# A change to a kernel

A Trainium2 kernel in raw Bass. Each change is traced through the code before it is run; then its result is given, and at the end why.

## The inputs

From the reference program:

~~~python
kernel_name = 'mk_adj_preln_d2_adj_512_130db9'
_drawn_inputs = setup_inputs
def setup_inputs(seed: int = 0):
    np.random.seed(seed)
    _w = jnp.asarray
    def _rec_inputs():
        import jax
        import jax.numpy as jnp
        _gk = jax.random.key(seed)
        x = 7.22e-05 + 1 * jax.random.normal(jax.random.fold_in(_gk, 1), (64, 256, 512), jnp.float32)
        _a = jax.random.bernoulli(jax.random.fold_in(_gk, 2), 0.125, (64, 256, 256))
        _a = jnp.logical_or(_a, jnp.swapaxes(_a, -1, -2))
        _a = jnp.logical_or(_a, jnp.eye(256, dtype=bool))
        _af = _a.astype(jnp.float32)
        _af = _af * jax.random.uniform(jax.random.fold_in(_gk, 3), (64, 256, 256), jnp.float32, 0.05, 1)
        adj = _af
        return x, adj
    x, adj = _rec_inputs()
    def _L0_gnn_setup():
        import jax, jax.numpy as jnp
        import numpy as np
        B, N, D = (8, 2048, 512)
        key = jax.random.key(seed)
        ks = jax.random.split(key, 8)
        scale = 0.5 / np.sqrt(D)
        x = jax.random.normal(ks[0], (B, N, D), dtype=jnp.float32)
        adj = jax.random.uniform(ks[1], (B, N, N), dtype=jnp.float32)
        Wq_w = jax.random.normal(ks[2], (D, D), dtype=jnp.float32) * scale
        Wk_w = jax.random.normal(ks[3], (D, D), dtype=jnp.float32) * scale
        Wv_w = jax.random.normal(ks[4], (D, D), dtype=jnp.float32) * scale
        Wq_b = jnp.zeros((D,), dtype=jnp.float32)
        Wk_b = jnp.zeros((D,), dtype=jnp.float32)
        Wv_b = jnp.zeros((D,), dtype=jnp.float32)
        return {'x': x, 'adj': adj, 'Wq_w': Wq_w, 'Wq_b': Wq_b, 'Wk_w': Wk_w, 'Wk_b': Wk_b, 'Wv_w': Wv_w, 'Wv_b': Wv_b}
    _L0_gnn_all = _L0_gnn_setup()
    _L0_gnn_in = {k: v for k, v in _L0_gnn_all.items() if k in ('Wq_w', 'Wq_b', 'Wk_w', 'Wk_b', 'Wv_w', 'Wv_b', )}
    del _L0_gnn_all
    def _L1_gnn_setup():
        import jax, jax.numpy as jnp
        import numpy as np
        EPS = 1e-06
        key = jax.random.key(seed)
        k1, k2, k3 = jax.random.split(key, 3)
        B, N, F, O = (8, 4096, 512, 512)
        x = jax.random.normal(k1, (B, N, F), dtype=jnp.float32)
        adj = jax.random.uniform(k2, (B, N, N), dtype=jnp.float32)
        W = jax.random.normal(k3, (O, 2 * F), dtype=jnp.float32) * (1.0 / np.sqrt(2 * F))
        return {'x': x, 'adj': adj, 'W': W}
    _L1_gnn_all = _L1_gnn_setup()
    _L1_gnn_in = {k: v for k, v in _L1_gnn_all.items() if k in ('W', )}
    del _L1_gnn_all
    return {
        "x": x,
        "adj": adj,
        "L0_gnn_Wq_w": _L0_gnn_in["Wq_w"],
        "L0_gnn_Wq_b": _L0_gnn_in["Wq_b"],
        "L0_gnn_Wk_w": _L0_gnn_in["Wk_w"],
        "L0_gnn_Wk_b": _L0_gnn_in["Wk_b"],
        "L0_gnn_Wv_w": _L0_gnn_in["Wv_w"],
        "L0_gnn_Wv_b": _L0_gnn_in["Wv_b"],
        "L1_gnn_W": _L1_gnn_in["W"],
    }
def setup_inputs(seed=0):
    import zlib
    import numpy as np
    out = dict(_drawn_inputs(seed))
    spreads = {'L0_gnn_Wq_b': (0.0, 0.1), 'L0_gnn_Wk_b': (0.0, 0.1), 'L0_gnn_Wv_b': (0.0, 0.1)}
    factors = {}
    for name, (base, spread) in spreads.items():
        noise = np.random.default_rng([zlib.crc32(name.encode()), seed]).standard_normal(out[name].shape)
        drawn = base * np.exp(spread * noise) if base else spread * noise
        out[name] = jnp.asarray(drawn.astype(out[name].dtype))
    for name, factor in factors.items():
        out[name] = (out[name] * factor).astype(out[name].dtype)
    return out
~~~

## The kernel

This version passes the check below. Parts that the changes do not touch are left out, as marked.

~~~python
from contextlib import ExitStack
import concourse.bass as bass
from concourse import mybir
F32 = mybir.dt.float32
F32R = mybir.dt.float32r
I32 = mybir.dt.int32
ALU = mybir.AluOpType
ACT = mybir.ActivationFunctionType
AX_X = mybir.AxisListType.X
P = 128
LN_EPS = 1e-5
DEG_EPS = 1e-6
Q = 32
A11, A12, S1, S3, S2, A22, S4 = range(1, 8)
T3, T1, T2, T4, B22, B21, B11 = range(1, 8)
PRODUCTS = (A11, A12, S1, S2, S3, A22, S4)
WEIGHTS = (B11, B21, T1, T2, T3, T4, B22)
ROUNDS = 2
PER_PAIR = len(PRODUCTS) * ROUNDS
X_BANK, Y_BANK, Z_BANK = (4, 2), (5, 6), (7, 3)
KP_BANK, V_BANK, SCORE_BANK = (5, 6, 2, 7), (3, 7, 0, 1), (0, 1)
AZ_BANK, AV_BANK, SUM_BANK = (1, 0, 4, 2), (3, 1, 0, 4), 7
LAST_AZ_BANK, LAST_AV_BANK, LAST_SUM_BANK = (1, 0, 7, 3), (5, 3, 7, 1), 6
TR_BANK, U_BANK, BIAS_BANK = (4, 5, 6, 7), 4, 0
def products_done(p, r):
    return ROUNDS * p + r + 1
def gnn_layers(nc, x, x_t, adj, adj_t, wq, bq, wk, bk, wv_t, bv, w1_t, out):
    graphs, nodes, dim = x.shape
    G = 2
    PAIRS = graphs // G
    NT = nodes // P
    T = G * NT
    DT = dim // P
    N = T * P
# ... lines 35 to 39 left out
    turned_d = nc.dram_tensor("turned_store", (2, G, P // Q, Q, P // Q, DT * NT * Q), F32, kind="Internal").ap()
    n_d = nc.dram_tensor("n_store", (2, P, DT, dim), F32, kind="Internal").ap()
    t_d = nc.dram_tensor("t_store", (2, P, DT, dim), F32, kind="Internal").ap()
    with ExitStack() as ctx:
        def sb(name, shape, dt=F32):
            return ctx.enter_context(nc.sbuf_tensor(name, shape, dt))
        def sem(name):
            return ctx.enter_context(nc.semaphore(name))
# ... lines 48 to 51 left out
        mix_h[T1], mix_l[T1] = n_h[:, 0:2, :], n_l[:, 0:2, :]
        mix_h[T2], mix_l[T2] = n_h[:, 2:4, :], n_l[:, 2:4, :]
        hT_h, hT_l = sb("hT_h", [P, DT, N], F32R), sb("hT_l", [P, DT, N], F32R)
        with nc.sbuf_tensor("g_full", [P, 2, 2, N], F32) as g_full:
            wz_raw = (g_full[:, 0], g_full[:, 1])
            u2 = (g_full[:, 0, 1, :], g_full[:, 1, 1, :])
        g_h, g_l = sb("g_h", [P, 2, N], F32R), sb("g_l", [P, 2, N], F32R)
        part_h = {A11: g_h[:, 0, :], A12: g_h[:, 1, :], S4: g_h[:, 0, :],
                  S1: hT_h[:, 0, :], S2: hT_h[:, 1, :], S3: hT_h[:, 2, :], A22: hT_h[:, 3, :]}
        part_l = {A11: g_l[:, 0, :], A12: g_l[:, 1, :], S4: g_l[:, 0, :],
                  S1: hT_l[:, 0, :], S2: hT_l[:, 1, :], S3: hT_l[:, 2, :], A22: hT_l[:, 3, :]}
        kz_h, kz_l = sb("kz_h", [P, 4, 512], F32R), sb("kz_l", [P, 4, 512], F32R)
        v_h, v_l = sb("v_h", [P, T, dim], F32R), sb("v_l", [P, T, dim], F32R)
        w_h, w_l = sb("w_h", [P, G, NT, nodes], F32R), sb("w_l", [P, G, NT, nodes], F32R)
        at_h, at_l = sb("at_h", [P, T, nodes], F32R), sb("at_l", [P, T, nodes], F32R)
        x_in = sb("x_in", [P, T, dim])
        xb = sb("xb", [P, T, dim])
        x1 = sb("x1", [P, T, dim])
        h = sb("h", [P, T, dim])
        y = sb("y", [P, dim])
        adjT = sb("adjT", [P, T, nodes])
        p0 = sb("p0", [P, ROUNDS, dim])
        p0_copy = (p0[:, 0], p0[:, 1])
        w = sb("w", [P, G, NT, nodes])
        ha1 = tuple(w[:, r, :, :].rearrange("p t n -> p (t n)") for r in range(ROUNDS))
        adj_in = w[:, :, :, :].rearrange("p g t n -> p (g t) n")
        wb_parts = w[:, :, :, :].rearrange("p g t n -> p g (t n)")
        blocks = sb("blocks", [P, Q // 8, DT, NT, Q])
        turned = sb("turned", [P, G, P // Q, DT, NT, Q])
        adj_last = blocks[:, :, :, :, :].rearrange("p j c t b -> p (j c t b)").rearrange("p (t n) -> p t n", n=nodes)
        turned_w = turned[:, :, :, :, :, :].rearrange("p g i c t b -> p (g i c t b)").rearrange("p (t o) -> p t o", o=dim)
        wh_raw = (x1[:, 0:2, :], x1[:, 2:4, :])
        mix_raw = {B11: wz_raw[0], B21: wz_raw[1], B22: wh_raw[1], T3: wb_parts, T1: wh_raw[0], T2: wh_raw[1], T4: wz_raw[1]}
        at_w = tuple(a[:, :, :].rearrange("p t n -> p (t n)").rearrange("p (k o) -> p k o", o=dim) for a in (at_h, at_l))
        kz_w = (kz_h[:, 0:2, :], kz_l[:, 0:2, :])
        ident = sb("ident", [P, P])
        diagonal = sb("diagonal", [P, P], I32)
        BLOCKS = N // Q
        block_sums = ident[:, 0:BLOCKS]
        beside = ident[0:Q, BLOCKS:5 * BLOCKS].rearrange("c (k n) -> c k n", n=BLOCKS)
        inverses = ident[0:Q, 5 * BLOCKS:7 * BLOCKS].rearrange("c (k n) -> c k n", n=BLOCKS)
        ones = sb("ones", [P, 2], F32R)
        minus_half = sb("minus_half", [P, NT])
        bv_b = sb("bv_b", [P, dim])
        u_b = sb("u_b", [P, dim])
        bq_c, bk_c = sb("bq_c", [P, DT]), sb("bk_c", [P, DT])
        kp_bias = sb("kp_bias", [P, DT])
        bqk = sb("bqk", [P, 1])
        key_bias = sb("key_bias", [P, T])
        stats = [sb(f"stats{n}", [P, T, 6]) for n in range(2)]
        mean_var = [sb(f"mean_var{n}", [P, T, 2]) for n in range(2)]
        var_eps = [sb(f"var_eps{n}", [P, T]) for n in range(2)]
        mean_sum = [sb(f"mean_sum{n}", [P, T]) for n in range(2)]
        rs = [sb(f"rs{n}", [P, 2, T]) for n in range(2)]
        half_rstd = [sb(f"half_rstd{n}", [P, T]) for n in range(2)]
        deg, deg_inv = sb("deg", [P, T]), sb("deg_inv", [P, T])
        sums, sum_inv = sb("sums", [P, T]), sb("sum_inv", [P, T])
        bank = [ctx.enter_context(nc.psum_tensor(f"bank{b}", [P, 512], F32)) for b in range(8)]
        wqk_loaded = [sem(f"wqk_loaded{o}") for o in range(DT)]
        bias_loaded, bv_loaded = sem("bias_loaded"), sem("bv_loaded")
        wv_loaded, wz_loaded, wh_loaded = sem("wv_loaded"), sem("wz_loaded"), sem("wh_loaded")
        consts, ident_zero, ident_done = sem("consts"), sem("ident_zero"), sem("ident_done")
        diagonal_done = sem("diagonal_done")
        parts_done, setup_psum = sem("parts_done"), sem("setup_psum")
        n_high, n_split = sem("n_high"), sem("n_split")
        n_stored, n_loaded = sem("n_stored"), [sem(f"n{k}_loaded") for k in range(2)]
        t_stored, t_loaded = sem("t_stored"), [sem(f"t{k + 1}_loaded") for k in range(2)]
        u_done, bias_columns_done = sem("u_done"), sem("bias_columns_done")
        wv_high, wv_split = sem("wv_high"), sem("wv_split")
        mixed, mix_high, mix_split = sem("mixed"), sem("mix_high"), sem("mix_split")
        b_high, b_split, t2_split = sem("b_high"), sem("b_split"), sem("t2_split")
        x_loaded, adj_loaded, adjT_loaded = sem("x_loaded"), sem("adj_loaded"), sem("adjT_loaded")
        h_turned, g_turned = sem("h_turned"), sem("g_turned")
        h_stored, g_stored = [sem(f"h_stored{g}") for g in range(G)], [sem(f"g_stored{g}") for g in range(G)]
        h_moved, g_moved = [sem(f"h_moved{g}") for g in range(G)], [sem(f"g_moved{g}") for g in range(G)]
        out_stored = [sem(f"out_stored{t}") for t in range(T)]
        stats_done = [sem(f"stats_done{n}") for n in range(2)]
        aggr_done = [sem(f"aggr_done{n}") for n in range(2)]
        moments_done = [sem(f"moments_done{n}") for n in range(2)]
        rstd_done = [sem(f"rstd_done{n}") for n in range(2)]
        shift_done = [sem(f"shift_done{n}") for n in range(2)]
        h_done = [sem(f"h_done{n}") for n in range(2)]
        key_bias_done, xb_done = sem("key_bias_done"), sem("xb_done")
        deg_done = sem("deg_done")
        first_psum, first_high, first_split = sem("first_psum"), sem("first_high"), sem("first_split")
        hT_high, hT_split = sem("hT_high"), sem("hT_split")
        combined, part_high, part_split = sem("combined"), sem("part_high"), sem("part_split")
        at_high, at_split = sem("at_high"), sem("at_split")
        kp_half, kp_psum, kp_high, kp_split = sem("kp_half"), sem("kp_psum"), sem("kp_high"), sem("kp_split")
        v_psum, v_high, v_split = sem("v_psum"), sem("v_high"), sem("v_split")
        p_psum, z_summed = sem("p_psum"), sem("z_summed")
        p0_copied, u2_copied, u3_copied = sem("p0_copied"), sem("u2_copied"), sem("u3_copied")
        ha1_done, ha0_done = sem("ha1_done"), sem("ha0_done")
        z_high, z_split = sem("z_high"), sem("z_split")
        score_psum, exp_done = sem("score_psum"), sem("exp_done")
        w_done, w_high, w_split, w_summed = sem("w_done"), sem("w_high"), sem("w_split"), sem("w_summed")
        sum_taken = sem("sum_taken")
        w_turned, blocks_summed, sums_beside = sem("w_turned"), sem("blocks_summed"), sem("sums_beside")
        sums_inverted, sums_spread = sem("sums_inverted"), sem("sums_spread")
        sum_psum, sum_inv_done = sem("sum_psum"), sem("sum_inv_done")
        av_psum, x1_done = sem("av_psum"), sem("x1_done")
        az_psum, y_done, x2_done = sem("az_psum"), sem("y_done"), sem("x2_done")
        rectified, last_x2 = sem("rectified"), sem("last_x2")
        def steps(engine, first_step, step, last_step, final_step):
            first_step()
            step(1)
            with engine.Fori(2, PAIRS - 1) as i:
                step(i)
            last_step(PAIRS - 1)
            final_step(PAIRS)
        def is_first(i):
            return isinstance(i, int) and i == 1
        def turned_tile(t):
            return turned[:, t // NT, :, :, t % NT, :].rearrange("p i c b -> p c i b")
        def by_blocks(transposed, t):
            return transposed[:, :, t * P:(t + 1) * P].rearrange("p c (i b) -> p c i b", b=Q)
        def quarter(g, k):
            return turned[:, g, :, 2 * k:2 * k + 2, :, :].rearrange("p i c t b -> p i (c t) b")
        def is_last(j):
            return isinstance(j, int) and j == PAIRS - 1
        def staged(j):
            place = xb[:, 0, :] if is_last(j) else y[:, :]
            return place.rearrange("p (i k b) -> p i k b", i=P // Q, b=Q)
        def part_source(j, m):
            return {A11: quarter(0, 0), A12: quarter(0, 1), A22: quarter(1, 1), S3: quarter(1, 0)}.get(m, staged(j))
        def part_blocks(part):
            return part.rearrange("p (k i b) -> p i k b", i=P // Q, b=Q)
        def split_w(engine, i, g):
            engine.wait_ge(w_high, G * i + g + 1)
            engine.tensor_tensor(w_l[:, g], w[:, g], w_h[:, g].bitcast(F32), ALU.subtract).then_inc(w_split, 1)
        def fold_w(engine, i, g):
            engine.wait_ge(w_split, G * i + g + 1)
            engine.tensor_tensor(w[:, g, 0, :], w[:, g, 0, :], w[:, g, 1, :], ALU.add).then_inc(w_summed, 1)
        block = ctx.enter_context(nc.Block())
        @block.sync
        def _(sp):
            def load_x(i):
                sp.dma_start(x_in[:, :, :], x_d[i]).then_inc(x_loaded, 16)
            def load_adjT(i):
                sp.dma_start(adjT[:, :, :], adjT_d[i]).then_inc(adjT_loaded, 16)
            def store_blocks(k, g, blocks_done, count, stored):
                sp.wait_ge(blocks_done, count)
                sp.dma_start(turned_d[k, g].rearrange("i a j n -> (i a) (j n)"),
                             blocks[:, :, :, :, :].rearrange("p j c t b -> p (j c t b)")).then_inc(stored[g], 16)
            def load_turned(k, g, moved):
                for jj in range(P // Q):
                    sp.dma_start(turned[jj * Q:(jj + 1) * Q, g].rearrange("a i c t b -> a i (c t b)"),
                                 turned_d[k, g, :, :, jj].rearrange("i a n -> a i n")).then_inc(moved[g], 16)
            def move_g(j):
                for g in range(G):
                    store_blocks(1, g, g_turned, T * j + NT * (g + 1), g_stored)
                    sp.wait_ge(g_stored[g], 16 * (j + 1))
                    load_turned(1, g, g_moved)
            def store_t(k):
                sp.wait_ge(*((mix_split, T1) if k == 0 else (t2_split, 1)))
                hi, lo = (at_w, kz_w)[k]
                sp.dma_start(t_d[0, :, 2 * k:2 * k + 2, :], hi.bitcast(F32)).then_inc(t_stored, 16)
                sp.dma_start(t_d[1, :, 2 * k:2 * k + 2, :], lo.bitcast(F32)).then_inc(t_stored, 16)
            def load_t(k):
                half = slice(2 * k, 2 * k + 2)
                sp.dma_start(n_h[:, half, :].bitcast(F32), t_d[0, :, half, :]).then_inc(t_loaded[k], 16)
                sp.dma_start(n_l[:, half, :].bitcast(F32), t_d[1, :, half, :]).then_inc(t_loaded[k], 16)
            def load_n(j, p):
                half = slice(2 * (p - 2), 2 * (p - 1))
                sp.wait_ge(p_psum, PER_PAIR * j + products_done(p, 1))
                sp.dma_start(n_h[:, half, :].bitcast(F32), n_d[0, :, half, :]).then_inc(n_loaded[p - 2], 16)
                sp.dma_start(n_l[:, half, :].bitcast(F32), n_d[1, :, half, :]).then_inc(n_loaded[p - 2], 16)
            def load_adj(i):
                sp.wait_ge(w_turned, i)
                sp.dma_start(adj_in, adj_d[i]).then_inc(adj_loaded, 16)
            def store_out(j, src):
                for t in range(T):
                    sp.wait_ge(x2_done, T * j + t + 1)
                    sp.dma_start(out_d[j, t], src[:, t, :]).then_inc(out_stored[t], 16)
            for o in range(DT):
                rows = slice(o * P, (o + 1) * P)
                sp.dma_start(x1[:, o, :], wq[rows]).then_inc(wqk_loaded[o], 16)
                sp.dma_start(xb[:, o, :], wk[rows]).then_inc(wqk_loaded[o], 16)
                if o == 0:
                    load_x(0)
                if o == 1:
                    sp.dma_start(bq_c[:, :], bq.rearrange("(t p) -> p t", p=P),
                                 allow_slow_non_contiguous=True).then_inc(bias_loaded, 16)
                    sp.dma_start(bk_c[:, :], bk.rearrange("(t p) -> p t", p=P),
                                 allow_slow_non_contiguous=True).then_inc(bias_loaded, 16)
            sp.dma_start(bv_b[:, :], bv.rearrange("(a d) -> a d", a=1).to_broadcast([P, dim])).then_inc(bv_loaded, 16)
            sp.dma_start(turned_w, wv_t.rearrange("(t p) o -> p t o", p=P)).then_inc(wv_loaded, 16)
            for k in range(2):
                sp.dma_start(wz_raw[k], w1_t[dim:2 * dim].rearrange("(t p) o -> p t o", p=P)[:, 2 * k:2 * k + 2, :]
                             ).then_inc(wz_loaded, 16)
            load_adjT(0)
            sp.wait_ge(setup_psum, DT)
            sp.wait_ge(parts_done, 2 * DT + 1)
            sp.dma_start(x1[:, :, :], w1_t[0:dim].rearrange("(t p) o -> p t o", p=P)).then_inc(wh_loaded, 16)
            sp.wait_ge(xb_done, T)
            load_x(1)
            def first_step():
                store_blocks(0, 0, h_turned, NT, h_stored)
                sp.wait_ge(h_stored[0], 16)
                load_turned(0, 0, h_moved)
                store_blocks(0, 1, h_turned, T, h_stored)
                store_t(0)
                sp.wait_ge(h_stored[1], 16)
                load_turned(0, 1, h_moved)
                store_t(1)
                sp.wait_ge(w_split, G)
                sp.dma_start(adj_in, adj_d[0]).then_inc(adj_loaded, 16)
                sp.wait_ge(n_split, DT)
                sp.dma_start(n_d[0], n_h[:, :, :].bitcast(F32)).then_inc(n_stored, 16)
                sp.dma_start(n_d[1], n_l[:, :, :].bitcast(F32)).then_inc(n_stored, 16)
                sp.wait_ge(at_split, 1)
                load_adjT(1)
            def step(i):
                j = i - 1
                if is_first(i):
                    sp.wait_ge(n_stored, 32)
                    sp.wait_ge(t_stored, 64)
                sp.wait_ge(kp_half, i + 1)
                load_t(0)
                sp.wait_ge(xb_done, T * (i + 1))
                load_x(i + 1)
                move_g(j)
                sp.wait_ge(kp_psum, DT * (i + 1))
                load_t(1)
                store_blocks(0, 0, h_turned, T * i + NT, h_stored)
                load_n(j, 2)
                load_n(j, 3)
                store_blocks(0, 1, h_turned, T * (i + 1), h_stored)
                load_turned(0, 0, h_moved)
                sp.wait_ge(h_stored[1], 16 * (i + 1))
                load_turned(0, 1, h_moved)
                store_out(j, x1)
                load_adj(i)
                sp.wait_ge(at_split, i + 1)
                load_adjT(i + 1)
            def last_step(i):
                j = i - 1
                sp.wait_ge(kp_half, i + 1)
                load_t(0)
                move_g(j)
                sp.wait_ge(kp_psum, DT * (i + 1))
                load_t(1)
                move_g(i)
                sp.dma_start(adj_last, adj_d[i]).then_inc(adj_loaded, 16)
                store_out(j, x1)
            def final_step(i):
                j = i - 1
                for t in range(T):
                    sp.wait_ge(*((last_x2, t + 1) if t < NT else (x2_done, T * j + t - NT + 1)))
                    sp.dma_start(out_d[j, t], x_in[:, t, :]).then_inc(out_stored[t], 16)
            steps(sp, first_step, step, last_step, final_step)
            for t in range(T):
                sp.wait_ge(out_stored[t], 16 * PAIRS)
        @block.gpsimd
        def _(pool):
            pool.memset(minus_half[:, :], -0.5).then_inc(consts, 1)
            pool.memset(y[:, :], 1.0).then_inc(consts, 1)
            pool.memset(ident[:, :], 0.0).then_inc(ident_zero, 1)
            pool.wait_ge(ident_zero, 1)
            pool.affine_select(out=ident[:, :], in_=ident[:, :], compare_op=ALU.not_equal, fill=1.0,
                               base=0, pattern=[[-1, P]], channel_multiplier=1).then_inc(ident_done, 1)
            pool.wait_ge(ident_done, 1)
            pool.tensor_scalar(diagonal[:, :], ident[:, :], -1.0, None, ALU.mult).then_inc(diagonal_done, 1)
            def scale_and_shift(n, i, g):
                tiles = slice(NT * g, NT * g + NT)
                pool.wait_ge(moments_done[n], 2 * (G * i + g + 1))
                pool.tensor_tensor(rs[n][:, 0, tiles], var_eps[n][:, tiles], minus_half[:, :],
                                   ALU.pow).then_inc(rstd_done[n], 1)
                pool.wait_ge(rstd_done[n], 2 * (G * i + g) + 1)
                pool.tensor_tensor(half_rstd[n][:, tiles], rs[n][:, 0, tiles], minus_half[:, :],
                                   ALU.mult).then_inc(rstd_done[n], 1)
                pool.wait_ge(rstd_done[n], 2 * (G * i + g) + 2)
                pool.tensor_tensor(rs[n][:, 1, tiles], mean_sum[n][:, tiles], half_rstd[n][:, tiles],
                                   ALU.mult).then_inc(shift_done[n], 1)
            def add_bv(i, t):
                if t == 0:
                    pool.wait_ge(x_loaded, 16 * (i + 1))
                pool.tensor_tensor(xb[:, t, :], x_in[:, t, :], bv_b[:, :], ALU.add).then_inc(xb_done, 1)
            def low_hT(i, t):
                pool.wait_ge(hT_high, T * (i - 1) + t + 1)
                pool.tensor_tensor(by_blocks(hT_l, t), turned_tile(t), by_blocks(hT_h, t).bitcast(F32),
                                   ALU.subtract).then_inc(hT_split, 1)
            def low_part(j, m):
                pool.wait_ge(part_high, 7 * j + m)
                pool.tensor_tensor(part_blocks(part_l[m]), part_source(j, m), part_blocks(part_h[m]).bitcast(F32),
                                   ALU.subtract).then_inc(part_split, 1)
            def low_mix(m):
                hi, lo = at_w if m == T1 else (mix_h[m][:, :, :], mix_l[m][:, :, :])
                pool.wait_ge(mix_high, m)
                pool.tensor_tensor(lo, mix_raw[m], hi.bitcast(F32), ALU.subtract).then_inc(mix_split, 1)
            def mix(dst, a, b):
                pool.tensor_tensor(dst, a, b, ALU.subtract).then_inc(mixed, 1)
            def low_at(i):
                pool.wait_ge(at_high, i + 1)
                pool.tensor_tensor(at_l[:, :, :], adjT[:, :, :], at_h[:, :, :].bitcast(F32),
                                   ALU.subtract).then_inc(at_split, 1)
            def begin(i):
                for t in range(T):
                    pool.wait_ge(x1_done, T * (i - 1) + t + 1)
                    add_bv(i, t)
                    if t in (1, 2):
                        scale_and_shift(1, i - 1, t - 1)
# ... lines 354 to 427 left out
        def _(pe):
# ... lines 429 to 435 left out
            def turn_first(dt):
                for t in range(T):
                    mm = pe.transpose(bank[TR_BANK[dt]][:, t * P:(t + 1) * P], h[:, t, dt * P:(dt + 1) * P], ident[:, :])
                mm.then_inc(first_psum, 1)
# ... lines 440 to 511 left out
            def v(i, t):
                if t >= 2:
                    pe.wait_ge(w_done, G * i + t - 1)
                rows = slice(t * P, (t + 1) * P)
                product(bank[V_BANK[t]][:, :], [(hT_h[:, c, rows], hT_l[:, c, rows], wv_h[:, c, :], wv_l[:, c, :])
                                                for c in range(DT)]).then_inc(v_psum, 1)
# ... lines 518 to 541 left out
            def az(j, t, dst):
                g, it = divmod(t, NT)
                rows = slice(it * P, (it + 1) * P)
                product(bank[dst][:, :],
                        [(at_h[:, c, rows], at_l[:, c, rows], kz_h[:, c, :], kz_l[:, c, :])
                         for c in range(NT * g, NT * (g + 1))]).then_inc(az_psum, 1)
# ... lines 548 to 562 left out
            def layer0(i):
                j = i - 1
                all_kp(i)
                pe.wait_ge(x1_done, T * j + 1)
                v(i, 0)
                pe.wait_ge(x1_done, T * (j + 1))
                for g in range(G):
                    scores(i, g)
                for t in range(1, T):
                    v(i, t)
            def step(i):
# ... lines 574 to 584 left out
                pe.wait_ge(part_split, 7 * j + S1)
                pe.wait_ge(t_loaded[0], 32 * (j + 1))
                pe.wait_ge(v_split, T * i + 2)
                strassen(j, 2, 0)
                strassen(j, 2, 1)
                pe.wait_ge(part_split, 7 * j + S2)
                pe.wait_ge(t_loaded[1], 32 * (j + 1))
                pe.wait_ge(p0_copied, ROUNDS * j + 1)
                strassen(j, 3, 0)
# ... lines 594 to 626 left out
            def last_step(i):
# ... lines 628 to 641 left out
                pe.wait_ge(part_split, 7 * j + S1)
                pe.wait_ge(t_loaded[0], 32 * (j + 1))
                pe.wait_ge(x1_done, T * i + 3)
                strassen(j, 2, 0)
                strassen(j, 2, 1)
                pe.wait_ge(part_split, 7 * j + S2)
                pe.wait_ge(t_loaded[1], 32 * (j + 1))
                pe.wait_ge(p0_copied, ROUNDS * j + 1)
                strassen(j, 3, 0)
# ... lines 651 to 717 left out
        def _(act):
            def high(dst, src, full, count, done):
                act.wait_ge(full, count)
                nc.scalar.activation(dst, src, ACT.Copy).then_inc(done, 1)
            def relu_norm(n, src, i, t):
                if t % NT == 0:
                    act.wait_ge(shift_done[n], G * i + t // NT + 1)
                nc.scalar.activation(h[:, t, :], src[:, t, :], ACT.Relu, bias=rs[n][:, 1, t:t + 1],
                                     scale=rs[n][:, 0, t:t + 1]).then_inc(h_done[n], 1)
            def high_hT(i, t):
                if t % NT == 0:
                    act.wait_ge(h_moved[t // NT], 64 * i)
                nc.scalar.activation(by_blocks(hT_h, t), turned_tile(t), ACT.Copy).then_inc(hT_high, 1)
            def high_mix(m):
                dst = {T1: at_w[0], T2: kz_w[0]}.get(m, mix_h[m][:, :, :])
                nc.scalar.activation(dst, mix_raw[m], ACT.Copy).then_inc(mix_high, 1)
            for t in range(T):
                relu_norm(0, x_in, 0, t)
# ... lines 736 to 741 left out
            def high_kp(i, dt):
                act.wait_ge(kp_psum, DT * i + dt + 1)
                nc.scalar.activation(kz_h[:, dt, :], bank[KP_BANK[dt]][:, :], ACT.Identity,
                                     bias=kp_bias[:, dt:dt + 1]).then_inc(kp_high, 1)
            def exp(i, g):
                act.wait_ge(score_psum, G * i + g + 1)
                for kt in range(NT):
                    keys = bank[SCORE_BANK[g]][:, kt * nodes:(kt + 1) * nodes]
                    nc.scalar.activation(keys, keys, ACT.Exp, bias=key_bias[:, NT * g + kt:NT * g + kt + 1]).then_inc(exp_done, 1)
            def high_v(i, t):
                high(v_h[:, t, :], bank[V_BANK[t]][:, :], v_psum, T * i + t + 1, v_high)
            def high_w(i, g):
                act.wait_ge(w_done, G * i + g + 1)
                nc.scalar.activation(w_h[:, g], w[:, g], ACT.Copy).then_inc(w_high, 1)
            def sums_side_by_side(i):
                act.wait_ge(blocks_summed, i)
                for k in range(P // Q):
                    nc.scalar.activation(beside[:, k, :], block_sums[k * Q:(k + 1) * Q, :], ACT.Copy).then_inc(sums_beside, 1)
            def spread_inverses(i):
                act.wait_ge(sums_inverted, 2 * i)
                for m in range(P // Q):
                    nc.scalar.activation(sum_inv[m * Q:(m + 1) * Q, :],
                                         inverses[:, 1, :].rearrange("c (t m) -> c m t", m=P // Q)[:, m, :],
                                         ACT.Copy).then_inc(sums_spread, 1)
            def high_part(j, m):
                nc.scalar.activation(part_blocks(part_h[m]), part_source(j, m), ACT.Copy).then_inc(part_high, 1)
            def copy_p0(j, r):
                act.wait_ge(p_psum, PER_PAIR * j + products_done(0, r))
                nc.scalar.activation(p0_copy[r], bank[X_BANK[r]][:, :], ACT.Copy).then_inc(p0_copied, 1)
            def copy_u3(j, r):
                act.wait_ge(p_psum, PER_PAIR * j + products_done(4, r))
                nc.scalar.activation(ha1[r], bank[X_BANK[r]][:, :], ACT.Copy).then_inc(u3_copied, 1)
            def copy_u2(j, r):
                act.wait_ge(p_psum, PER_PAIR * j + products_done(3, r))
                nc.scalar.activation(u2[r], bank[X_BANK[r]][:, :], ACT.Copy).then_inc(u2_copied, 1)
            def high_z(j, t):
                g, r = divmod(t, NT)
                if g == 0:
                    high(kz_h[:, t, :], bank[Y_BANK[r]][:, :], z_summed, ROUNDS * j + r + 1, z_high)
                else:
                    high(kz_h[:, t, :], bank[X_BANK[r]][:, :], p_psum, PER_PAIR * j + products_done(5, r), z_high)
            def high_at(i):
                nc.scalar.activation(at_h[:, :, :], adjT[:, :, :], ACT.Copy).then_inc(at_high, 1)
            def first_step():
                act.wait_ge(bias_columns_done, 2)
                high_kp(0, 0)
                high(mix_h[B22][:, :, :], mix_raw[B22], wh_loaded, 16, b_high)
                high_kp(0, 1)
                for m in (B21, B11):
                    nc.scalar.activation(mix_h[m][:, :, :], mix_raw[m], ACT.Copy).then_inc(b_high, 1)
                act.wait_ge(mixed, 1)
                high_mix(T3)
                high_kp(0, 2)
                high_kp(0, 3)
                act.wait_ge(key_bias_done, T)
                for t in range(T):
                    relu_norm(0, x_in, 1, t)
                act.wait_ge(mix_split, T3)
                for g in range(G):
                    exp(0, g)
                high_v(0, 0)
                for g in range(G):
                    high_w(0, g)
                act.wait_ge(mixed, 2)
                high_mix(T1)
                high_v(0, 1)
                act.wait_ge(mixed, 3)
                high_mix(T2)
                high_v(0, 2)
                high_hT(1, 0)
                high_hT(1, 1)
                high_v(0, 3)
                high_hT(1, 2)
                high_hT(1, 3)
                act.wait_ge(mixed, 4)
                high_mix(T4)
                act.wait_ge(adjT_loaded, 16)
                act.wait_ge(t_stored, 32)
                high_at(0)
            def layer0(i):
                j = i - 1
                src = x1
                act.wait_ge(key_bias_done, T * (i + 1))
                relu_norm(1, src, j, 0)
                relu_norm(1, src, j, 1)
                if is_first(i):
                    act.wait_ge(t_stored, 64)
                high_kp(i, 0)
                high_kp(i, 1)
                relu_norm(1, src, j, 2)
                relu_norm(1, src, j, 3)
                high_kp(i, 2)
                high_kp(i, 3)
                high_v(i, 0)
                exp(i, 0)
                exp(i, 1)
                high_w(i, 0)
                if is_first(i):
                    act.wait_ge(mix_split, 3)
                    act.wait_ge(b_split, 3)
                else:
                    act.wait_ge(p_psum, PER_PAIR * j)
                    act.wait_ge(y_done, T * j - NT)
                act.wait_ge(g_moved[0], 64 * (j + 1))
                high_part(j, A11)
                high_part(j, A12)
                high_w(i, 1)
            def step(i):
                j = i - 1
                layer0(i)
                act.wait_ge(g_turned, T * (j + 1))
                relu_norm(0, x_in, i + 1, 0)
                relu_norm(0, x_in, i + 1, 1)
                high_v(i, 1)
                high_v(i, 2)
                act.wait_ge(v_psum, T * (i + 1))
                act.wait_ge(combined, 4 * j + 1)
                high_part(j, S1)
                act.wait_ge(combined, 4 * j + 2)
                high_part(j, S3)
                relu_norm(0, x_in, i + 1, 2)
                relu_norm(0, x_in, i + 1, 3)
                high_v(i, 3)
                copy_p0(j, 0)
                copy_p0(j, 1)
                act.wait_ge(combined, 4 * j + 3)
                high_part(j, S2)
                high_part(j, A22)
                high_z(j, 0)
                high_z(j, 1)
                act.wait_ge(combined, 4 * j + 4)
                act.wait_ge(p_psum, PER_PAIR * j + products_done(0, 1))
                high_part(j, S4)
                copy_u2(j, 0)
                copy_u2(j, 1)
                act.wait_ge(w_turned, i)
                copy_u3(j, 0)
                copy_u3(j, 1)
                sums_side_by_side(i)
                high_z(j, 2)
                high_z(j, 3)
                spread_inverses(i)
                act.wait_ge(p_psum, PER_PAIR * j + products_done(5, 1))
                for t in range(T):
                    high_hT(i + 1, t)
                act.wait_ge(adjT_loaded, 16 * (i + 1))
                act.wait_ge(az_psum, T * (j + 1))
# ... lines 889 to 954 left out
        def _(dve):
            def low(dst, src, high_part, high_done, count, done):
                dve.wait_ge(high_done, count)
                nc.vector.tensor_tensor(dst, src, high_part.bitcast(F32), ALU.subtract).then_inc(done, 1)
            def turn(t, done):
                nc.vector.transpose(blocks[:, :, :, t % NT, :].rearrange("p j c b -> p c j b"),
                                    h[:, t, :].rearrange("p (c j b) -> p c j b", c=DT, b=Q)).then_inc(done, 1)
            def turn_h(i, g):
                dve.wait_ge(h_done[0], T * i + NT * (g + 1))
                if g:
                    dve.wait_ge(h_stored[0], 16 * i)
                for t in range(NT * g, NT * (g + 1)):
                    turn(t, h_turned)
            def turn_g(j, g):
                dve.wait_ge(h_done[1], T * j + NT * (g + 1))
                if g:
                    dve.wait_ge(g_stored[0], 16 * (j + 1))
                for t in range(NT * g, NT * (g + 1)):
                    turn(t, g_turned)
            def tile_stats(n, src, t):
                nc.vector.bn_stats(stats[n][:, t, :], src[:, t, :]).then_inc(stats_done[n], 1)
            def moments(n, i, g):
                tiles = slice(NT * g, NT * g + NT)
                dve.wait_ge(stats_done[n], T * i + NT * (g + 1))
                nc.vector.tensor_tensor(mean_sum[n][:, tiles], stats[n][:, tiles, 1], stats[n][:, tiles, 4],
                                        ALU.add).then_inc(moments_done[n], 1)
                for t in range(NT * g, NT * g + NT):
                    nc.vector.bn_aggr(mean_var[n][:, t, :], stats[n][:, t, :]).then_inc(aggr_done[n], 1)
                dve.wait_ge(aggr_done[n], T * i + NT * (g + 1))
                nc.vector.tensor_scalar(var_eps[n][:, tiles], mean_var[n][:, tiles, 1], LN_EPS, None,
                                        ALU.add).then_inc(moments_done[n], 1)
            def layer0_stats(i, g):
                dve.wait_ge(x_loaded, 16 * (i + 1))
                for t in range(NT * g, NT * (g + 1)):
                    tile_stats(0, x_in, t)
                moments(0, i, g)
            def degrees(i):
                dve.wait_ge(adj_loaded, 16 * (i + 1))
                nc.vector.tensor_reduce(deg[:, :], adj_last if is_last(i) else adj_in, AX_X, ALU.add).then_inc(deg_done, 1)
                dve.wait_ge(deg_done, 3 * i + 1)
                nc.vector.tensor_scalar(deg[:, :], deg[:, :], DEG_EPS, None, ALU.max).then_inc(deg_done, 1)
                dve.wait_ge(deg_done, 3 * i + 2)
                nc.vector.reciprocal(deg_inv[:, :], deg[:, :]).then_inc(deg_done, 1)
            def key_bias_of(i, t, ahead=True):
                if t % NT == 0:
                    dve.wait_ge(h_done[0], T * i + t + NT)
                if ahead and t == 0:
                    dve.wait_ge(exp_done, T * i)
                nc.vector.tensor_tensor_reduce(h[:, t, :], h[:, t, :], u_b[:, :], 1.0, bqk[:, 0:1],
                                               ALU.mult, ALU.add, key_bias[:, t:t + 1]).then_inc(key_bias_done, 1)
# ... lines 1005 to 1020 left out
            for dt in range(DT):
                low(hT_l[:, dt, :], bank[TR_BANK[dt]][:, :], hT_h[:, dt, :], first_high, dt + 1, first_split)
            for t in range(DT):
                low(n_l[:, t, :], bank[t][:, :], n_h[:, t, :], n_high, t + 1, n_split)
            dve.wait_ge(setup_psum, DT + 1)
            dve.wait_ge(diagonal_done, 1)
# ... lines 1027 to 1029 left out
            nc.vector.tensor_copy(bqk[:, :], bank[BIAS_BANK][:, DT:DT + 1]).then_inc(bias_columns_done, 1)
            low(wv_l[:, :, :], turned_w, wv_h[:, :, :], wv_high, 1, wv_split)
            dve.wait_ge(bias_columns_done, 2)
            dve.wait_ge(u_done, 1)
            def low_kp(i, dt):
                dve.wait_ge(kp_high, DT * i + dt + 1)
                nc.vector.scalar_tensor_tensor(out=kz_l[:, dt, :], in0=bank[KP_BANK[dt]][:, :],
                                               scalar=kp_bias[:, dt:dt + 1], in1=kz_h[:, dt, :].bitcast(F32),
                                               op0=ALU.add, op1=ALU.subtract).then_inc(kp_split, 1)
            def low_hT(i, t):
                dve.wait_ge(hT_high, T * (i - 1) + t + 1)
                nc.vector.tensor_tensor(by_blocks(hT_l, t), turned_tile(t), by_blocks(hT_h, t).bitcast(F32),
                                        ALU.subtract).then_inc(hT_split, 1)
            def weigh(i, g):
                if g == 0:
                    dve.wait_ge(adjT_loaded, 16 * (i + 1))
                dve.wait_ge(exp_done, T * i + NT * (g + 1))
                nc.vector.tensor_tensor(w[:, g], bank[SCORE_BANK[g]][:, :].rearrange("p (t n) -> p t n", n=nodes),
                                        adjT[:, NT * g:NT * (g + 1), :], ALU.mult).then_inc(w_done, 1)
            def low_v(i, t):
                low(v_l[:, t, :], bank[V_BANK[t]][:, :], v_h[:, t, :], v_high, T * i + t + 1, v_split)
            def combine(dst, a, b, op):
                nc.vector.tensor_tensor(dst, a, b, op).then_inc(combined, 1)
            def combine_s1(j):
                dve.wait_ge(g_moved[1], 64 * (j + 1))
                combine(staged(j), quarter(1, 0), quarter(1, 1), ALU.add)
            def combine_s3(j):
                dve.wait_ge(combined, 4 * j + 1)
                combine(quarter(1, 0), quarter(0, 0), quarter(1, 0), ALU.subtract)
            def combine_s2(j):
                dve.wait_ge(part_split, 7 * j + S1)
                combine(staged(j), staged(j), quarter(0, 0), ALU.subtract)
            def combine_s4(j):
                dve.wait_ge(part_split, 7 * j + S2)
                combine(staged(j), quarter(0, 1), staged(j), ALU.subtract)
            def sum_z(j, r):
                dve.wait_ge(p_psum, PER_PAIR * j + products_done(1, r))
                dve.wait_ge(p0_copied, ROUNDS * j + r + 1)
                nc.vector.tensor_tensor(bank[Y_BANK[r]][:, :], bank[Y_BANK[r]][:, :], p0_copy[r], ALU.add).then_inc(z_summed, 1)
            def low_z(j, t):
                g, r = divmod(t, NT)
                low(kz_l[:, t, :], bank[(Y_BANK if g == 0 else X_BANK)[r]][:, :], kz_h[:, t, :], z_high, T * j + t + 1, z_split)
            def sum_ha1(j, r):
                dve.wait_ge(u3_copied, ROUNDS * j + r + 1)
                nc.vector.tensor_tensor(ha1[r], bank[Z_BANK[r]][:, :], ha1[r], ALU.add).then_inc(ha1_done, 1)
            def sum_ha0(j, r):
                dve.wait_ge(p_psum, PER_PAIR * j + products_done(6, r))
                dve.wait_ge(u2_copied, ROUNDS * j + r + 1)
                nc.vector.tensor_tensor(u2[r], bank[Z_BANK[r]][:, :], u2[r], ALU.add).then_inc(ha0_done, 1)
# ... lines 1079 to 1085 left out
            def layer1_x(j, t, az_bank, place):
                dve.wait_ge(y_done, T * j + t + 1)
                nc.vector.scalar_tensor_tensor(out=place[:, t, :], in0=bank[az_bank][:, :], scalar=0.0, in1=place[:, t, :],
                                               op0=ALU.max, op1=ALU.add).then_inc(x2_done, 1)
# ... lines 1090 to 1096 left out
            def layer0_result(i, t, av_bank, dst, free=None):
                dve.wait_ge(xb_done, T * i + t + 1)
                dve.wait_ge(av_psum, T * i + t + 1)
                if free is not None:
                    dve.wait_ge(out_stored[t], free)
                nc.vector.scalar_tensor_tensor(out=dst[:, t, :], in0=bank[av_bank][:, :],
                                               scalar=sum_inv[:, t:t + 1], in1=xb[:, t, :],
                                               op0=ALU.mult, op1=ALU.add).then_inc(x1_done, 1)
            def layer1_stats(i, t, src):
                dve.wait_ge(x1_done, T * i + t + 1)
                tile_stats(1, src, t)
            def turn_w(i):
                dve.wait_ge(key_bias_done, T * (i + 1) + 1)
                dve.wait_ge(w_summed, G * i)
                own = h[:, 0, :]
                nc.vector.transpose(own.rearrange("p (g j b) -> p g j b", g=G, b=Q),
                                    w[:, :, 0, :].rearrange("p g (j b) -> p g j b", b=Q)).then_inc(w_turned, 1)
                dve.wait_ge(w_turned, i)
                nc.vector.tensor_reduce(block_sums, own.rearrange("p (n b) -> p n b", b=Q), AX_X,
                                        ALU.add).then_inc(blocks_summed, 1)
            def invert_sums(i):
                dve.wait_ge(sums_beside, P // Q * i)
                nc.vector.tensor_reduce(inverses[:, 0, :], beside.rearrange("c k n -> c n k"), AX_X,
                                        ALU.add).then_inc(sums_inverted, 1)
                dve.wait_ge(sums_inverted, 2 * i - 1)
                nc.vector.reciprocal(inverses[:, 1, :], inverses[:, 0, :]).then_inc(sums_inverted, 1)
            def sum_inverses(n, sum_bank, place):
                dve.wait_ge(sum_psum, n + 1)
                own = place.rearrange("p (t n) -> p t n", t=T)
                every = bank[sum_bank][:, :].rearrange("p (t n) -> p t n", t=T)
                mask = diagonal[:, :].rearrange("p (a n) -> p a n", a=1).to_broadcast([P, T, P])
                nc.vector.tensor_tensor(own.bitcast(I32), every.bitcast(I32), mask,
                                        ALU.bitwise_and).then_inc(sum_taken, 1)
                dve.wait_ge(sum_taken, 2 * n + 1)
                nc.vector.tensor_reduce(sums[:, :], own, AX_X, ALU.add).then_inc(sum_taken, 1)
                dve.wait_ge(sum_taken, 2 * n + 2)
                nc.vector.reciprocal(sum_inv[:, :], sums[:, :]).then_inc(sum_inv_done, 1)
                dve.wait_ge(sum_inv_done, n + 1)
            def finish_layer0(i, av_banks, dst, free):
                layer0_result(i, 0, av_banks[0], dst, free)
                layer1_stats(i, 0, dst)
                layer0_result(i, 1, av_banks[1], dst, free)
                layer0_result(i, 2, av_banks[2], dst, free)
                layer1_stats(i, 1, dst)
                moments(1, i, 0)
                layer0_result(i, 3, av_banks[3], dst, free)
                layer1_stats(i, 2, dst)
                layer1_stats(i, 3, dst)
                moments(1, i, 1)
            def low_b(m):
                low(mix_l[m][:, :, :], mix_raw[m], mix_h[m][:, :, :], b_high, m - T4, b_split)
            def first_step():
                for t in range(T):
                    key_bias_of(0, t, ahead=False)
                    low_kp(0, t)
                layer0_stats(1, 0)
                layer0_stats(1, 1)
                turn_h(1, 0)
                low_b(B22)
                weigh(0, 0)
                turn_h(1, 1)
                weigh(0, 1)
                low_v(0, 0)
                low_b(B21)
                low_v(0, 1)
                key_bias_of(1, 0)
                low_v(0, 2)
                key_bias_of(1, 1)
                low(kz_w[1], mix_raw[T2], kz_w[0], mix_high, T2, t2_split)
                low_v(0, 3)
                sum_inverses(0, SUM_BANK, y[:, :])
                dve.wait_ge(mixed, 3)
                dve.wait_ge(mix_split, T1)
                layer0_result(0, 0, AV_BANK[0], x1)
                layer1_stats(0, 0, x1)
                layer0_result(0, 1, AV_BANK[1], x1)
                low_hT(1, 2)
                low_hT(1, 3)
                dve.wait_ge(mixed, 4)
                dve.wait_ge(t2_split, 1)
                layer0_result(0, 2, AV_BANK[2], x1)
                layer1_stats(0, 1, x1)
                moments(1, 0, 0)
                layer0_result(0, 3, AV_BANK[3], x1)
                layer1_stats(0, 2, x1)
                layer1_stats(0, 3, x1)
                moments(1, 0, 1)
                key_bias_of(1, 2)
                key_bias_of(1, 3)
            def layer0(i):
                j = i - 1
                degrees(j)
                dve.wait_ge(h_stored[1], 16 * i)
                dve.wait_ge(hT_split, T * i)
                turn_g(j, 0)
                for dt in range(DT):
                    low_kp(i, dt)
                if is_first(i):
                    low_b(B11)
                turn_g(j, 1)
                low_v(i, 0)
                weigh(i, 0)
            def step(i):
                j = i - 1
                layer0(i)
                layer0_stats(i + 1, 0)
                weigh(i, 1)
                layer0_stats(i + 1, 1)
                low_v(i, 1)
                if not is_first(i):
                    dve.wait_ge(x2_done, T * j)
                combine_s1(j)
                combine_s3(j)
                low_v(i, 2)
                dve.wait_ge(g_stored[1], 16 * (j + 1))
                turn_h(i + 1, 0)
                low_v(i, 3)
                combine_s2(j)
                sum_z(j, 0)
                sum_z(j, 1)
                low_z(j, 0)
                low_z(j, 1)
                combine_s4(j)
                dve.wait_ge(part_split, 7 * j + A22)
                turn_h(i + 1, 1)
                key_bias_of(i + 1, 0)
                turn_w(i)
                sum_ha1(j, 0)
                sum_ha1(j, 1)
                key_bias_of(i + 1, 1)
                key_bias_of(i + 1, 2)
                invert_sums(i)
                low_z(j, 2)
                key_bias_of(i + 1, 3)
                low_z(j, 3)
                dve.wait_ge(deg_done, 3 * (j + 1))
                sum_ha0(j, 0)
                layer1_result(j, 0, AZ_BANK[0], x1)
                sum_ha0(j, 1)
                layer1_result(j, 1, AZ_BANK[1], x1)
                layer1_result(j, 2, AZ_BANK[2], x1)
                layer1_result(j, 3, AZ_BANK[3], x1)
                dve.wait_ge(sums_spread, P // Q * i)
                finish_layer0(i, AV_BANK, x1, 16 * (j + 1))
            def last_step(i):
                j = i - 1
                layer0(i)
                weigh(i, 1)
                low_v(i, 1)
# ... lines 1246 to 1301 left out
_OUT = (64, 256, 512)
def kernel(**inputs):
# ... lines 1304 to 1315 left out
    args = [nc.dram_tensor(name, a.shape, F32, kind="ExternalInput").ap() for name, a in arrays.items()]
    out = nc.dram_tensor("out", _OUT, F32, kind="ExternalOutput").ap()
# ... lines 1318 to 1321 left out
~~~

## The check

Each version is built for the chip and then run in the instruction-level simulator with its race detector on. The run must end, and the outputs must be finite and agree with the reference within bounds. A version can fail by a data race, a semaphore race, a deadlock, NaN or inf, wrong values, a read of memory that it has not written, or a refusal by the build. The simulator fills memory that was never written with NaN and refuses most reads of bytes that still belong to an earlier tile.

## Change 1, to the kernel above

~~~diff
--- before.py
+++ after.py
@@ -250,9 +250,9 @@
                 sp.wait_ge(h_stored[0], 16)
                 load_turned(0, 0, h_moved)
                 store_blocks(0, 1, h_turned, T, h_stored)
-                store_t(0)
                 sp.wait_ge(h_stored[1], 16)
                 load_turned(0, 1, h_moved)
+                store_t(0)
                 store_t(1)
                 sp.wait_ge(w_split, G)
                 sp.dma_start(adj_in, adj_d[0]).then_inc(adj_loaded, 16)
@@ -1161,10 +1161,9 @@
                 low_v(0, 1)
                 key_bias_of(1, 0)
                 low_v(0, 2)
-                key_bias_of(1, 1)
-                low(kz_w[1], mix_raw[T2], kz_w[0], mix_high, T2, t2_split)
                 low_v(0, 3)
                 sum_inverses(0, SUM_BANK, y[:, :])
+                low(kz_w[1], mix_raw[T2], kz_w[0], mix_high, T2, t2_split)
                 dve.wait_ge(mixed, 3)
                 dve.wait_ge(mix_split, T1)
                 layer0_result(0, 0, AV_BANK[0], x1)
@@ -1181,8 +1180,8 @@
                 layer1_stats(0, 2, x1)
                 layer1_stats(0, 3, x1)
                 moments(1, 0, 1)
-                key_bias_of(1, 2)
-                key_bias_of(1, 3)
+                for t in range(1, T):
+                    key_bias_of(1, t)
             def layer0(i):
                 j = i - 1
                 degrees(j)
~~~

### Trace

1. The hunks in order.
   - Hunk 1 (`sp` `first_step`): `store_t(0)` moves below `sp.wait_ge(h_stored[1], 16)` and `load_turned(0, 1, h_moved)`. It touches `at_h`/`at_l`, `turned`, `t_stored`, `mix_split`.
   - Hunk 2 (`dve` `first_step`): `key_bias_of(1, 1)` leaves its place. `low(kz_w[1], mix_raw[T2], ...)` moves below `low_v(0, 3)` and `sum_inverses`. It touches `h[:, 1]`, `key_bias`, `kz_l[:, 0:2]`, `x1[:, 2:4]`, `t2_split`.
   - Hunk 3: `key_bias_of(1, t)` for t = 1, 2, 3 closes the function.

2. `load_turned(0, 1)` loses the preceding wait `mix_split >= T1` (2). Did that wait protect `turned`? The older content is `turned_w` (Wv). Its DVE reader is `low(wv_l..., turned_w, wv_h..., wv_high, 1, wv_split)`, and that low waits for the `wv_high` split. It stands before the `turn_h(1, g)` transposes on the DVE queue. `h_turned` = 4 allows the store, `h_stored[1]` = 16 allows the load. `load_turned(0, 0)` writes its half with no `mix_split` wait either, behind `h_turned` = 2. No `mix_raw` entry lies in `turned`. Those lines order the load.

3. The loaded half is read by `high_hT(1, 2)` behind `h_moved[1] >= 64`, four DMAs of 16. Moving the load earlier cannot let `hT_h` be overwritten early: ACT has `high_v(0, 3)`, waiting `v_psum` 4, before `high_hT(1, 2)`.

4. Who overwrites the source of the later `store_t(0)`? `at_w` is `at_h` and `at_l`. `high_at(0)` writes `at_h` after `t_stored >= 32`; `low_at(0)` follows `at_high` 1. Both remain behind the store.

5. Can `t_stored >= 32` be met by `store_t(1)`? The four increments of 16 share one semaphore. The Trainium skill says completion is not FIFO per issuing engine. In the old order no wait on `t_stored` stood between the two stores either: `h_stored[1]` concerns a DMA issued before `store_t(0)`, and `t2_split` says nothing of it. So this exposure is not created by the diff. The separator that remains is `t2_split` 1, which now comes later, after `sum_inverses`, while `store_t(0)` needs `mix_split` 2 only. The gap may shrink or grow; some risk remains.

6. Does SP close a cycle? `h_stored[1]` needs `turn_h(1, 1)`, which needs `h_done[0]` 8 and `h_stored[0]` 16. ACT issues those `relu_norm` calls before its `t_stored` wait, its last wait in `first_step`. SP has already issued both producers, so the path runs forward.

7. `low` for T2 now follows `sum_inverses(0, ...)`, which waits `sum_psum` 1. Would the sum need `t2_split`? The sums use the split weights, and printed consumers of `t2_split` are only `store_t(1)` and the later DVE wait. The PE and Pool `first_step` lines are left out. The sum has no data use of `kz_l[:, 0:2]` holding T2, so no printed line forms a cycle. `mix_high` 3 comes from ACT after `mixed` 3, and DVE waited on `mixed` 3 immediately afterwards already.

8. Is the source alive for that later read? It is `x1[:, 2:4]`. `layer0_result(0, 0)` and `(0, 1)` write `x1[:, 0]` and `x1[:, 1]`; tile 2 is written after `dve.wait_ge(t2_split, 1)`, still present. The destination `kz_l[:, 0:2]` is stored by `store_t(1)` behind `t2_split`. The next writer, `low_kp(1, 0)`, follows `high_kp(1, 0)`, which waits `t_stored` 64. Both ends hold.

9. SP's following waits come later too: `w_split` 2, the `adj_d[0]` load, `n_split`, `at_split` 1, `load_adjT(1)`. `degrees(0)` reads adjacency only in `layer0(1)`, after DVE has finished `first_step`. Nothing printed in DVE `first_step` waits for these loads.

10. `key_bias_of(1, 1)` runs with `t % NT = 1`, so it has no wait of its own. `key_bias_of(1, 0)` remains earlier and waits `h_done[0]` 4+0+2 = 6 and `exp_done` 4. The t = 2 call waits `h_done[0]` 8. Inputs are ready.

11. Could `h[:, 1]` be replaced before the delayed in-place product? The next writer is ACT `relu_norm(1, src, 0, 1)` in `layer0(1)`, behind `key_bias_done >= 8`. Counts are 4 from pair 0, then 5 at t = 0 and 6, 7, 8 at the end. All eight precede it. `exp(1, g)` comes after that gate as well. `sum_inverses` uses `y` and does not touch `h`. Later totals, such as `turn_w(1)` needing 9, are unchanged.

12. All operands and sizes are old ones; only order moves. The riskiest new access is `load_turned(0, 1)` without `mix_split`, closed by DVE order through `h_turned` 4 and `h_stored[1]`. The moved T2 split is closed by the retained `t2_split` wait. The forecast is a pass, with doubt left for unseen PE and Pool waits and the shared `t_stored`.

Verdict before the run: it passes the check (chance of passing: 87 in 100).

### Result

The version failed with a semaphore race.

~~~text
SemaphoreRace: Activation (I-2152) waits for semaphore $120 t_stored >= 32, which can be met by SP (I-88) (incremented it to 16), SP (I-89) (incremented it to 32) and also by SP (I-91) (incremented it to 48), SP (I-92) (incremented it to 64): on hardware the wait may pass after either.
~~~

## Trying a fix

Activation's wait `t_stored >= 32` in `first_step` counts `store_t(0)`, I-88 and I-89. I-91 and I-92 are `store_t(1)`, which SP issues after `t2_split` 1 only; `t2_split` comes from DVE's T2 split and proves nothing of the first pair. Step 5 saw this exposure but held that the diff did not create it. Before, `load_turned(0, 1)` followed `store_t(0)` on SP's queue, so ACT's earlier wait `h_moved[1] >= 64`, in `high_hT(1, 2)`, likely vouched for the store's increments. Hunk 1 moved the store behind that load and removed this cover. The repair must order increments 48 and 64 after 16 and 32. An SP wait between the stores does this and keeps the moved store.

~~~diff
--- before.py
+++ after.py
@@ -254,4 +254,5 @@
                 load_turned(0, 1, h_moved)
                 store_t(0)
+                sp.wait_ge(t_stored, 32)
                 store_t(1)
                 sp.wait_ge(w_split, G)
~~~

At SP's new wait only 32 increments can exist, so it passes only when `store_t(0)` has landed, and both increments of `store_t(1)` come after those that ACT counts. No total changes, and ACT's wait for 64 keeps its meaning. `store_t(0)` needs only `mix_split` 2 and is already issued, so no cycle appears among printed lines. A second race hidden in left-out Pool or PE lines remains possible, but seems unlikely. Chance of passing: 88 in 100.

The patched version passed the check.

The run confirms that ordering `store_t(1)` behind `store_t(0)` removes the race; nothing was run on a chip. The patch cures the fault and gives up the overlap of the two stores. "The repair must order increments 48 and 64 after 16 and 32" is false: a count per store would also do. The cover that the cause gives to `h_moved[1] >= 64` is marked likely and was not tested alone, nor was any hunk.

## Why change 1 failed

The rule is in the Trainium skill's DMA page: each engine posts its own +1, and DMAs in flight on one semaphore can fill each other's count. With 128 partitions and 16 engines per DMA, eight engines posting four increments each give 32 while the other eight have posted none. `high_at(0)` could then overwrite `at_h` before it is stored, and `low_at(0)` later `at_l`. On a chip that could store wrong values (not run).

The trace in hindsight. Step 5 reached the place and then let it go. It noted that the four increments share one semaphore and that completion is not FIFO, but set this aside as "not created by the diff" and called `t2_split` "the separator that remains". That signal holds back the issue of `store_t(1)` and says nothing about the landing of `store_t(0)`. Step 4 went wrong on the same point: it took `t_stored >= 32` as proof that `high_at(0)` and `low_at(0)` stay behind the store.

The step looked between the two stores for an SP wait on `t_stored`, found none in either order, and concluded that nothing had changed. It did not ask what ACT had already waited for before its own wait on `t_stored`, although the diff took the `h_stored[1]` wait and the four loads of `load_turned(0, 1, h_moved)` from between the stores. In the old order those loads followed `store_t(0)` on the same rings, and a DMA's semaphore increment lands only after every earlier write of its engine, so `h_moved[1] >= 64` would show that `store_t(0)` had posted all its increments. Step 12 then reduced the finding to residual doubt and named `load_turned(0, 1)` as the riskiest access, when it was the wait on `t_stored`. The counts in steps 3, 6, 10 and 11 hold on a recount.

To carry over. When a change moves DMAs around two groups that share a semaphore, check every wait for a partial total. The later group's increments must be ordered after the increments that the wait counts or after the wait itself, or something the waiting engine has already waited for must show that the counted increments have landed. Without any of these, the later DMAs can fill the count; a semaphore per group avoids the question.
